# A change to a kernel

A Trainium2 kernel in raw Bass. Each change is traced through the code before it is run; then its result is given, and at the end why.

## The inputs

The reference program's inputs, by name, type and shape:

~~~text
L0_attn_x: float32 [16, 512, 256]
L0_attn_norm_scale: float32 [256]
L0_attn_norm_bias: float32 [256]
L0_attn_W_in: float32 [256, 1024]
L0_attn_conv_w: float32 [512, 3]
L0_attn_conv_b: float32 [512]
L0_attn_W_dt: float32 [512, 512]
L0_attn_b_dt: float32 [512]
L0_attn_A_log: float32 [512, 16]
L0_attn_D_param: float32 [512]
L0_attn_W_B: float32 [512, 16]
L0_attn_W_C: float32 [512, 16]
L0_attn_W_out: float32 [512, 256]
L0_ffn_gate_weight: float32 [16, 256]
L0_ffn_e_bias: float32 [16]
L0_ffn_gate_proj: float32 [16, 128, 256]
L0_ffn_up_proj: float32 [16, 128, 256]
L0_ffn_down_proj: float32 [16, 256, 128]
L0_c: float32 [16, 256]
L0_wmod: float32 [256, 1536]
~~~

## The kernel

This version passes the check below. Parts that the changes do not touch are left out, as marked.

~~~python
from contextlib import ExitStack
import concourse.bass as bass
from concourse import mybir
F32 = mybir.dt.float32
BF16 = mybir.dt.bfloat16
ALU = mybir.AluOpType
ACT = mybir.ActivationFunctionType
AX = mybir.AxisListType
P = 128
ENGINES = ("tensor", "vector", "scalar", "gpsimd", "sync")
class Token:
    def __init__(self, engine, part, sem, step):
        self.engine, self.part, self.sem, self.step = engine, part, sem, step
        self.waited = False
        self.count = 0
class Program:
    def __init__(self, nc, sems, dma_sems):
        self.nc, self.sems, self.dma_sems = nc, sems, dma_sems
        self.parts = []
    def begin(self, loop=None):
        self.parts.append({"loop": loop, "queue": {e: [] for e in ENGINES}, "tokens": []})
    def op(self, engine, emit, after=()):
        part = self.parts[-1]
        tok = Token(engine, len(self.parts) - 1, self.sems[engine], 1)
        self._queue(part, engine, emit, after, tok)
        return tok
    def before(self, *names):
        return [Token(n, -1, self.sems.get(n) or self.dma_sems[n], 1) for n in names]
    def dma(self, engine, stream, emit, after=()):
        part = self.parts[-1]
        tok = Token(engine, len(self.parts) - 1, self.dma_sems[stream], 16)
        tok.waited = True
        self._queue(part, engine, emit, after, tok)
        return tok
    def _queue(self, part, engine, emit, after, tok):
        flat = []
        for t in after:
            flat += [t] if isinstance(t, Token) else list(t or ())
        after = flat
        part["queue"][engine].append((emit, after, tok))
        part["tokens"].append(tok)
        for t in after:
            t.waited = True
    def close(self):
        totals = {}
        for part in self.parts:
            last = {}
            for t in part["tokens"]:
                last[t.sem] = t
            for t in last.values():
                t.waited = True
            local = {}
            for t in part["tokens"]:
                if t.waited:
                    local[t.sem] = local.get(t.sem, 0) + t.step
                    t.count = local[t.sem]
            part["base"] = dict(totals)
            part["per_turn"] = local
            turns = 1 if part["loop"] is None else part["loop"][1] - part["loop"][0]
            for s, n in local.items():
                totals[s] = totals.get(s, 0) + n * turns
        self.totals = totals
    def replay(self, eng, engine):
        for index, part in enumerate(self.parts):
            if part["loop"] is None:
                self._run(eng, engine, index, part, None)
            elif part["queue"][engine]:
                with eng.Fori(*part["loop"]) as i:
                    self._run(eng, engine, index, part, i)
    def _run(self, eng, engine, index, part, i):
        seen = {}
        for emit, after, tok in part["queue"][engine]:
# ... lines 73 to 76 left out
            for sem, local in need.items():
# ... lines 78 to 85 left out
                elif value:
                    eng.wait_ge(sem, value)
            made = emit(eng, i)
            if tok.waited:
                made.then_inc(tok.sem, tok.step)
def interleave(*streams):
    done = [0] * len(streams)
    live = list(range(len(streams)))
    while live:
        k = min(live, key=lambda s: (done[s] + 1) / streams[s][1])
        try:
            next(streams[k][0])
            done[k] += 1
        except StopIteration:
            live.remove(k)
def build(nc, d, out):
    NB, T, H = d["L0_attn_x"].shape
    INNER = d["L0_attn_W_dt"].shape[0]
    NS = d["L0_attn_A_log"].shape[1]
    E, I, _ = d["L0_ffn_gate_proj"].shape
    NMOD = 6
    TT, HK, DK = T // P, H // P, INNER // P
    BC = 2 * NS
    SPLIT = 3
    NGRP, GRP = 4, E // 4
    EPS = 1e-5
    NEG = -3.0e38
    UNITS_HALF = NS
    RING, BC_RING = 6, 3
    FULL = P // 4
    assert BC == FULL and I == P and E <= FULL and DK == 4 and TT * H == 2 * T
    ctx = ExitStack()
    with ctx:
        def sb(name, shape, dt=F32):
            return ctx.enter_context(nc.sbuf_tensor(name, shape, dt))
# ... lines 121 to 124 left out
        gate_t = sb("gate_t", [P, E, HK, I])
        up_t = sb("up_t", [P, E, HK, I])
        down_t = sb("down_t", [I, E, H])
        router_t = sb("router_t", [P, HK, E])
        ident = sb("ident", [P, P])
        sel = sb("sel", [SPLIT * FULL, BC, P], BF16)
# ... lines 131 to 139 left out
        minus_half = sb("minus_half", [P, TT])
        xt = sb("xt", [P, TT, H])
        ht = sb("ht", [P, TT, H])
        z = sb("z", [P, TT, H])
        x1 = sb("x1", [P, TT, H])
        xn_t = sb("xn_t", [P, HK, T])
        h2_t = sb("h2_t", [P, HK, T])
        mod_row = sb("mod_row", [P, 4, H])
        gb_row = sb("gb_row", [P, H])
        mod_col = sb("mod_col", [P, 2 * HK])
        xb = sb("xb", [P, DK, T])
        gz = sb("gz", [P, DK, T])
        dt = sb("dt", [P, DK, T])
        dtx = sb("dtx", [P, DK, T])
        unit = sb("unit", [P, RING, 2, T])
        b_bc = sb("b_bc", [P, BC_RING, T])
        c_bc = sb("c_bc", [P, BC_RING, T])
        conv = sb("conv", [P, 2, T])
        tnh = sb("tnh", [P, 2, T])
        bc_stack = sb("bc_stack", [SPLIT * FULL, T], BF16)
        w_stack = sb("w_stack", [SPLIT * FULL, T], BF16)
        rest = sb("rest", [SPLIT * FULL, T])
        second = sb("second", [SPLIT * FULL, T], BF16)
        act = sb("act", [P, 2, T])
        etanh = sb("etanh", [P, T])
        st = sb("st", [P, TT, 6])
        mv = sb("mv", [P, TT, 2])
        ve = sb("ve", [P, TT])
        rstd = sb("rstd", [P, TT])
        st2 = sb("st2", [P, TT, 6])
# ... lines 170 to 191 left out
        r_den = sb("r_den", [P, TT])
        r_rec = sb("r_rec", [P, TT])
        w3 = sb("w3", [P, TT, SPLIT * FULL])
        flat = unit[:, :, :, :].rearrange("p r a t -> p (r a t)")
        wmod = flat[:, 0:2 * NMOD * H].rearrange("p (k n) -> p k n", k=2)
        stage = [flat[:, q * 4 * H:(q + 1) * 4 * H] for q in range(3, 6)]
        c_t = dtx[:, 0, 0:2 * NB].rearrange("p (k b) -> p k b", k=2)
        c_th = dtx[:, 0, 64:64 + 2 * NB].rearrange("p (k b) -> p k b", k=2)
        c_si = dtx[:, 0, 128:128 + 2 * NB].rearrange("p (k b) -> p k b", k=2)
        modr = dt[0:NB, :, :].rearrange("p a t -> p (a t)")
        gabs = gz[0:NB, 0, 0:H]
        gsgn = gz[0:NB, 1, 0:H]
        ybank = ctx.enter_context(nc.psum_tensor("ybank", [P, 2, T], F32))
        mbank = ctx.enter_context(nc.psum_tensor("mbank", [P, 2, T], F32))
        abank = [ctx.enter_context(nc.psum_tensor(f"abank{k}", [P, T], F32)) for k in range(2)]
        wbank = [ctx.enter_context(nc.psum_tensor(f"wbank{k}", [P, T], F32)) for k in range(2)]
        mod_dram = nc.dram_tensor("mod_scratch", (NB, NMOD * H), F32, kind="Internal").ap()
        sems = {e: ctx.enter_context(nc.semaphore(f"done_{e}")) for e in ENGINES}
        dma_sems = {s: ctx.enter_context(nc.semaphore(f"dma_{s}")) for s in
                    ("weights", "stage0", "stage1", "stage2", "x", "mods", "gb", "cols", "out")}
        pr = Program(nc, sems, dma_sems)
        def pe(emit, *after):
            return pr.op("tensor", emit, after)
        def ve_(emit, *after):
            return pr.op("vector", emit, after)
        def pause(*after):
            ve_(lambda e, i: e.memset(mark[:, :], 0.0), *after)
        def sc(emit, *after):
            return pr.op("scalar", emit, after)
        def po(emit, *after):
            return pr.op("gpsimd", emit, after)
        last = {}
        work = {"turn": 0, "free": [None, None]}
        def fill(matmuls, *after):
            k = work["turn"] % 2
            work["turn"] += 1
            work["k"] = k
            tok = None
            for n, m in enumerate(matmuls):
                waits = (*after, work["free"][k]) if n == 0 else ()
                tok = pe(lambda e, i, m=m, b=wbank[k]: m(e, i, b), *waits)
            return wbank[k], tok
        def freed(tok):
            work["free"][work["k"]] = tok
            return tok
        def setup():
            loads = []
            def load(dst, src):
                loads.append(pr.dma("sync", "weights", lambda e, i: e.dma_start(dst, src)))
            for k in range(2):
# ... lines 242 to 279 left out
            last["halved"] = ve_(lambda e, i: e.tensor_scalar(a_neg[:, :, :], a_neg[:, :, :], -1.0, None, ALU.mult), t)
# ... lines 281 to 311 left out
            for n, (src, dst, split) in enumerate(chunks):
# ... lines 313 to 334 left out
                free[n % 3] = m
        def norm_rows(src, dst, stats, after, free_dst):
            s_, m_, v_, r_ = stats
            toks = [ve_(lambda e, i, t=t: e.bn_stats(s_[:, t, :], src[:, t, :]), after) for t in range(TT)]
            pause(toks[-1])
            toks = [ve_(lambda e, i, t=t: e.bn_aggr(m_[:, t, :], s_[:, t, :])) for t in range(TT)]
            t1 = ve_(lambda e, i: e.tensor_scalar(v_[:, :], m_[:, :, 1], EPS, None, ALU.add), toks[-1])
            t2 = po(lambda e, i: e.tensor_tensor(r_[:, :], v_[:, :], minus_half[:, :], ALU.pow), t1, last["const"])
            yield
            for t in range(TT):
                tok = ve_(lambda e, i, t=t: e.tensor_scalar(dst[:, t, :], src[:, t, :], m_[:, t, 0:1], r_[:, t:t + 1],
                                                            ALU.subtract, ALU.mult), t2, free_dst)
            last["normed"] = tok
            yield
        def split3(bank, filled, stack, free_stack):
            a = sc(lambda e, i: e.activation(stack[:, :], bank[0:SPLIT * FULL, :], ACT.Copy), filled, free_stack)
            r = freed(ve_(lambda e, i: e.tensor_tensor(rest[:, :], bank[0:SPLIT * FULL, :], stack[:, :], ALU.subtract),
                          a, last.get("rest")))
            s2 = sc(lambda e, i: e.activation(second[:, :], rest[:, :], ACT.Copy), r)
            p1 = sc(lambda e, i: e.activation(stack[FULL:2 * FULL, :], second[FULL:2 * FULL, :], ACT.Copy), s2)
            r2 = po(lambda e, i: e.tensor_tensor(rest[2 * FULL:, :], rest[2 * FULL:, :], second[2 * FULL:, :],
                                                 ALU.subtract), s2)
            done = sc(lambda e, i: e.activation(stack[2 * FULL:, :], rest[2 * FULL:, :], ACT.Copy), r2, p1)
            last["rest"] = done
            return done
        def front():
            x_in, mods = d["L0_attn_x"], mod_dram
            row = lambda i: 0 if i is None else i
            def x_row(i):
                v = x_in.rearrange("b (t p) h -> p b t h", p=P)
                return v[:, bass.ds(row(i), 1), :, :].rearrange("p b t h -> p (b t) h")
            def mod_slice(i, a, b):
                return mods[bass.ds(row(i), 1), a:b]
# ... lines 368 to 374 left out
            t = po(lambda e, i: e.tensor_tensor(ht[:, :, :], ht[:, :, :], bcast(1), ALU.mult), last["normed"], md)
            t = po(lambda e, i: e.tensor_tensor(ht[:, :, :], ht[:, :, :], bcast(0), ALU.add), t)
            last["h"] = t
            yield
            yield from norm_rows(ht, z, (st, mv, ve, rstd), t, last.get("z_read"))
            normed = last["normed"]
            for k in range(HK):
                bank, m = fill([lambda e, i, b, t=t_, k=k: e.transpose(
                    b[:, t * P:(t + 1) * P], z[:, t, k * P:(k + 1) * P], ident[:, :]) for t_ in range(TT)],
                    normed, last["ident"])
                last["z_read"] = m
                xn = freed(sc(lambda e, i, k=k, bank=bank: e.activation(
                    xn_t[:, k, :], bank[:, :], ACT.Identity, bias=n_bias[:, k:k + 1], scale=n_scale[:, k:k + 1]),
                    m, last.get("xn_read")))
                yield
            for m_ in range(2 * DK):
                bank, m = fill([lambda e, i, b, k=k, m_=m_: e.matmul(
                    b[:, :], w_in[:, k, m_ * P:(m_ + 1) * P], xn_t[:, k, :], start=k == 0, stop=k == HK - 1)
                    for k in range(HK)], xn)
                last["xn_read"] = m
                if m_ < DK:
                    q, cv, th = m_, conv[:, m_ % 2, :], tnh[:, m_ % 2, :]
                    t0 = sc(lambda e, i, q=q, cv=cv, bank=bank: e.activation(
                        cv, bank[:, :], ACT.Identity, bias=conv_b[:, q:q + 1], scale=conv_w[:, q, 1:2]),
                        m, last.get(f"conv{q % 2}"), last["halved"])
                    t0 = ve_(lambda e, i, q=q, cv=cv, bank=bank: e.scalar_tensor_tensor(
                        out=cv[:, 1:T], in0=bank[:, 0:T - 1], scalar=conv_w[:, q, 0:1], in1=cv[:, 1:T],
                        op0=ALU.mult, op1=ALU.add), t0, last["halved"])
                    t0 = freed(ve_(lambda e, i, q=q, cv=cv, bank=bank: e.scalar_tensor_tensor(
                        out=cv[:, 0:T - 1], in0=bank[:, 1:T], scalar=conv_w[:, q, 2:3], in1=cv[:, 0:T - 1],
                        op0=ALU.mult, op1=ALU.add), t0))
                    t1 = sc(lambda e, i, cv=cv, th=th: e.activation(th, cv, ACT.Tanh), t0, last.get(f"tnh{q % 2}"))
                    t1 = ve_(lambda e, i, q=q, cv=cv, th=th: e.scalar_tensor_tensor(
                        out=xb[:, q, :], in0=th, scalar=1.0, in1=cv, op0=ALU.add, op1=ALU.mult), t1)
                    last[f"conv{q % 2}"] = last[f"tnh{q % 2}"] = last["xb"] = t1
                else:
                    q, th = m_ - DK, tnh[:, m_ % 2, :]
# ... lines 412 to 434 left out
            last["dt"] = t2
            last["dtx"] = po(lambda e, i: e.tensor_tensor(dtx[:, :, :], dt[:, :, :], xb[:, :, :], ALU.mult), t2, last["xb"])
            yield
        def scan():
            NU = 2 * UNITS_HALF
            u_done, b_done, c_done, scan_done, g_done, add_done, sum_done = {}, {}, {}, {}, {}, {}, {}
            def broadcast(k):
                n, s = k % NS, k % BC_RING
                for rowi, dst, made, free in ((n, b_bc, b_done, u_done.get(k - BC_RING)),
                                              (NS + n, c_bc, c_done, g_done.get(k - BC_RING))):
                    free = free or last.get("bring")
                    bank, m = fill([lambda e, i, b, rowi=rowi: e.matmul(
                        b[:, :], sel[:, rowi, :], bc_stack[:, :], start=True, stop=True)], last["bc"], last["sel"])
                    last["bc_read"] = m
                    made[k] = freed(sc(lambda e, i, dst=dst, s=s, bank=bank: e.activation(
                        dst[:, s, :], bank[:, :], ACT.Copy), m, free))
            def drive(k):
                q, r, s = k // NS, k % RING, k % BC_RING
                u_done[k] = po(lambda e, i: e.tensor_tensor(
                    unit[:, r, :, :], dtx[:, 2 * q:2 * q + 2, :], b_bc[:, s:s + 1, :].to_broadcast([P, 2, T]), ALU.mult),
                    b_done[k], last["dtx"], sum_done.get(k // 2 - RING // 2) or last.get("sums"))
            def recur(k):
                q, n, r = k // NS, k % NS, k % RING
                for a in range(2):
                    ex = sc(lambda e, i, a=a: e.activation(
                        abank[a][:, :], dt[:, 2 * q + a, :], ACT.Exp, scale=a_neg[:, 2 * q + a, n:n + 1]),
                        last["dt"], scan_done.get((k - 1, a)) or last.get("scans"))
                    scan_done[k, a] = ve_(lambda e, i, a=a: e.tensor_tensor_scan(
                        unit[:, r, a, :], abank[a][:, :], unit[:, r, a, :], 0.0, ALU.mult, ALU.add), ex, u_done[k])
                last["dtexp"] = ex
            def times_c(k):
                r, s = k % RING, k % BC_RING
                g_done[k] = ve_(lambda e, i: e.tensor_tensor(
                    unit[:, r, :, :], unit[:, r, :, :], c_bc[:, s:s + 1, :].to_broadcast([P, 2, T]), ALU.mult),
                    scan_done[k, 1], c_done[k])
            def add_pair(k):
                q, p = k // NS, k // 2
                r0, r1 = (k - 1) % RING, k % RING
                add_done[p] = po(lambda e, i: e.tensor_tensor(
                    unit[:, r0, :, :], unit[:, r0, :, :], unit[:, r1, :, :], ALU.add), g_done[k])
                first, final = k % NS == 1, k % NS == NS - 1
                for a in range(2):
                    sum_done[p] = pe(lambda e, i, a=a: e.matmul(
                        ybank[:, a, :], ident[:, :], unit[:, r0, a, :], start=first, stop=final),
                        add_done[p], last.get("y_read") if first else None)
            def finish(q):
                s = sum_done[(q + 1) * NS // 2 - 1]
                for a in range(2):
                    m = 2 * q + a
                    t0 = ve_(lambda e, i, a=a, m=m: e.scalar_tensor_tensor(
                        out=xb[:, m, :], in0=xb[:, m, :], scalar=d_par[:, m:m + 1], in1=ybank[:, a, :],
                        op0=ALU.mult, op1=ALU.add), s)
                    last["y_read"] = t0
                    last["y2"] = ve_(lambda e, i, m=m: e.tensor_tensor(
                        dt[:, m, :], xb[:, m, :], gz[:, m, :], ALU.mult), t0, last["dtexp"])
            broadcast(0)
            broadcast(1)
            drive(0)
            yield
            for k in range(NU):
                if k + 2 < NU:
                    broadcast(k + 2)
                if k + 1 < NU:
                    drive(k + 1)
                recur(k)
                if k >= 1:
                    times_c(k - 1)
                if k >= 2 and k % 2 == 0:
                    add_pair(k - 1)
                if k == NS + 1:
                    pass
                if k == NS:
                    finish(0)
                yield
            times_c(NU - 1)
            add_pair(NU - 1)
            finish(1)
            last["bring"] = g_done[NU - 1]
            last["scans"] = scan_done[NU - 1, 1]
            last["sums"] = sum_done[NU // 2 - 1]
            last["dtx_read"] = u_done[NU - 1]
            yield
        def project():
            out_t = None
            for t in range(TT):
                for k in range(DK):
                    out_t = pe(lambda e, i, t=t, k=k: e.matmul(
                        ybank[:, :, :].rearrange("p a n -> p (a n)")[:, t * H:(t + 1) * H],
                        dt[:, k, t * P:(t + 1) * P], w_out[:, k, :],
                        start=(k == 0 and t % 2 == 0), stop=(k == DK - 1), skip_group_check=True),
                        last["y2"], last["y_read"], last["halved"])
            last["y2_read"] = out_t
            yb = ybank[:, :, :].rearrange("p a (t h) -> p (a t) h", h=H)
            t0 = ve_(lambda e, i: e.tensor_tensor(ht[:, :, :], yb, ht[:, :, :], ALU.add), out_t, last["h"])
            last["y_read"] = t0
            t0 = po(lambda e, i: e.tensor_tensor(ht[:, :, :], ht[:, :, :],
                                                 mod_row[:, 2:3, :].to_broadcast([P, TT, H]), ALU.mult), t0)
            last["x1"] = po(lambda e, i: e.tensor_tensor(x1[:, :, :], xt[:, :, :], ht[:, :, :], ALU.add),
                            t0, last.get("moe_add"))
            yield
        def route(shift):
            row = lambda i: (NB - 1) if i is None else i - shift
            src = lambda i, a, b: mod_dram[bass.ds(row(i), 1), a:b]
            gb = pr.dma("sync", "gb", lambda e, i: e.dma_start(
# ... lines 539 to 608 left out
            last["w3_read"] = m
            last["w"] = split3(bank, m, w_stack, last.get("w_read"))
            yield
        def experts(shift):
            row = lambda i: (NB - 1) if i is None else i - shift
            mb = mbank[:, :, :].rearrange("p a n -> p (a n)")
            a_done = {}
            def down(e_, tiles):
                for t in tiles:
                    last["down"] = pe(lambda e, i, t=t: e.matmul(
                        mb[:, t * H:(t + 1) * H], act[:, e_ % 2, t * P:(t + 1) * P], down_t[:, e_, :],
                        start=(e_ == 0 and t % 2 == 0), stop=(e_ == E - 1), skip_group_check=True),
                        a_done[e_], last.get("moe_read"))
            down_done = {}
            for e_ in range(E):
                a = act[:, e_ % 2, :]
                bank, m = fill([lambda e, i, b, k=k: e.matmul(
                    b[:, :], gate_t[:, e_, k, :], h2_t[:, k, :], start=k == 0, stop=k == HK - 1)
                    for k in range(HK)], last["h2"])
                t0 = sc(lambda e, i, bank=bank: e.activation(etanh[:, :], bank[:, :], ACT.Tanh, scale=0.5),
                        m, last.get("etanh_read"))
                t1 = freed(ve_(lambda e, i, a=a, bank=bank: e.scalar_tensor_tensor(
                    out=a, in0=etanh[:, :], scalar=1.0, in1=bank[:, :], op0=ALU.add, op1=ALU.mult),
                    t0, down_done.get(e_ - 2) or last.get("down")))
                last["etanh_read"] = t1
                if e_:
                    down(e_ - 1, (0, 1))
                yield
                bank, m = fill([lambda e, i, b, k=k: e.matmul(
                    b[:, :], up_t[:, e_, k, :], h2_t[:, k, :], start=k == 0, stop=k == HK - 1)
                    for k in range(HK)])
                last["h2_read"] = m
                t1 = freed(ve_(lambda e, i, a=a, bank=bank: e.tensor_tensor(a, a, bank[:, :], ALU.mult), m, t1))
                if e_:
                    down(e_ - 1, (2, 3))
                    down_done[e_ - 1] = last["down"]
                yield
                bank, m = fill([lambda e, i, b: e.matmul(
                    b[:, :], sel[:, e_, :], w_stack[:, :], start=True, stop=True)], last["w"])
                last["w_read"] = m
                a_done[e_] = freed(ve_(lambda e, i, a=a, bank=bank: e.tensor_tensor(a, a, bank[:, :], ALU.mult), m, t1))
                yield
            down(E - 1, (0, 1, 2, 3))
            mo = mbank[:, :, :].rearrange("p a (t h) -> p (a t) h", h=H)
            t0 = ve_(lambda e, i: e.tensor_tensor(z2[:, :, :], mo, gb_row[:, :].rearrange(
                "p (a h) -> p a h", a=1).to_broadcast([P, TT, H]), ALU.mult), last["down"], last["gb"],
                last["z2_read"], last.get("out"))
            last["moe_read"] = last["gb_read"] = t0
            t0 = po(lambda e, i: e.tensor_tensor(z2[:, :, :], z2[:, :, :], x1[:, :, :], ALU.add), t0)
            last["moe_add"] = t0
            last["out"] = last["z2_read"] = pr.dma("sync", "out", lambda e, i: e.dma_start(
                out.rearrange("b (t p) h -> p b t h", p=P)[:, bass.ds(row(i), 1), :, :].rearrange(
                    "p b t h -> p (b t) h"), z2[:, :, :]), [t0])
            yield
        z2 = sb("z2", [P, TT, H])
        F, R, S, M = 21, 10, 34, 49
        pr.begin()
        setup()
        for g in (front, scan, project):
            for _ in g():
                pass
        if work["turn"] % 2:
            work["turn"] += 1
        pr.begin(loop=(1, NB))
        turn0 = work["turn"]
        work["free"] = [pr.before("scalar", "vector")] * 2
        for name in ("ident", "sel", "const", "mod", "halved"):
            last[name] = None
        for name, who in (("h2_read", "tensor"), ("w_read", "tensor"), ("down", "tensor"), ("w3_read", "tensor"),
                          ("moe_read", "vector"), ("gb_read", "vector"), ("etanh_read", "vector"),
                          ("h2", "scalar"), ("moe_add", "gpsimd"), ("z2_read", "out"), ("out", "out")):
            last[name] = pr.before(who)
        interleave((front(), F), (route(1), R))
        interleave((scan(), S), (experts(1), M))
        for _ in project():
            pass
        work["turn"] += (work["turn"] - turn0) % 2
        assert (work["turn"] - turn0) % 2 == 0, "the work banks take turns evenly in the loop"
        pr.begin()
        for g in (route(0), experts(0)):
            for _ in g:
                pass
        pr.close()
        ctx.enter_context(nc.allow_non_contiguous_dma(reason="small vectors onto partitions"))
        block = ctx.enter_context(nc.Block())
        @block.tensor
        def _(eng):
            pr.replay(eng, "tensor")
        @block.vector
        def _(eng):
            pr.replay(eng, "vector")
        @block.scalar
        def _(eng):
            pr.replay(eng, "scalar")
        @block.gpsimd
        def _(eng):
            pr.replay(eng, "gpsimd")
        @block.sync
        def _(eng):
            pr.replay(eng, "sync")
            eng.wait_ge(dma_sems["out"], pr.totals[dma_sems["out"]])
_INS = ['L0_attn_x', 'L0_attn_norm_scale', 'L0_attn_norm_bias', 'L0_attn_W_in', 'L0_attn_conv_w', 'L0_attn_conv_b',
        'L0_attn_W_dt', 'L0_attn_b_dt', 'L0_attn_A_log', 'L0_attn_D_param', 'L0_attn_W_B', 'L0_attn_W_C',
        'L0_attn_W_out', 'L0_ffn_gate_weight', 'L0_ffn_e_bias', 'L0_ffn_gate_proj', 'L0_ffn_up_proj',
        'L0_ffn_down_proj', 'L0_c', 'L0_wmod']
def kernel(**inputs):
# ... lines 715 to 720 left out
    for name in _INS:
        a = _np.ascontiguousarray(inputs[name])
        arrays[f"in_{name}_dram"] = a
        aps[name] = nc.dram_tensor(f"in_{name}_dram", a.shape, _mybir.dt.from_np(a.dtype), kind="ExternalInput").ap()
    shape = inputs["L0_attn_x"].shape
    out = nc.dram_tensor("out_0_dram", shape, _mybir.dt.float32, kind="ExternalOutput").ap()
# ... lines 727 to 730 left out
~~~

## The check

Each version is built for the chip and then run in the instruction-level simulator with its race detector on. The run must end, and the outputs must be finite and agree with the reference within bounds. A version can fail by a data race, a semaphore race, a deadlock, NaN or inf, wrong values, a read of memory that it has not written, or a refusal by the build. The simulator fills memory that was never written with NaN and refuses most reads of bytes that still belong to an earlier tile.

## Change 1, to the kernel above

~~~diff
--- before.py
+++ after.py
@@ -33,10 +33,7 @@
         self._queue(part, engine, emit, after, tok)
         return tok
     def _queue(self, part, engine, emit, after, tok):
-        flat = []
-        for t in after:
-            flat += [t] if isinstance(t, Token) else list(t or ())
-        after = flat
+        after = flat(after)
         part["queue"][engine].append((emit, after, tok))
         part["tokens"].append(tok)
         for t in after:
@@ -88,6 +85,10 @@
             made = emit(eng, i)
             if tok.waited:
                 made.then_inc(tok.sem, tok.step)
+def flat(tokens):
+    if isinstance(tokens, Token):
+        return [tokens]
+    return [t for x in tokens or () for t in flat(x)]
 def interleave(*streams):
     done = [0] * len(streams)
     live = list(range(len(streams)))
@@ -111,7 +112,8 @@
     EPS = 1e-5
     NEG = -3.0e38
     UNITS_HALF = NS
-    RING, BC_RING = 6, 3
+    RING, BC_RING, MOE_RING = 8, 4, 4
+    HT = T // 2
     FULL = P // 4
     assert BC == FULL and I == P and E <= FULL and DK == 4 and TT * H == 2 * T
     ctx = ExitStack()
@@ -140,9 +142,7 @@
         minus_half = sb("minus_half", [P, TT])
         xt = sb("xt", [P, TT, H])
         ht = sb("ht", [P, TT, H])
-        z = sb("z", [P, TT, H])
         x1 = sb("x1", [P, TT, H])
-        xn_t = sb("xn_t", [P, HK, T])
         h2_t = sb("h2_t", [P, HK, T])
         mod_row = sb("mod_row", [P, 4, H])
         gb_row = sb("gb_row", [P, H])
@@ -154,14 +154,15 @@
         unit = sb("unit", [P, RING, 2, T])
         b_bc = sb("b_bc", [P, BC_RING, T])
         c_bc = sb("c_bc", [P, BC_RING, T])
-        conv = sb("conv", [P, 2, T])
-        tnh = sb("tnh", [P, 2, T])
+        conv, tnh, xn_t = unit[:, 0, :, :], unit[:, 1, :, :], unit[:, 3, :, :]
+        z = unit[:, 2, :, :].rearrange("p a t -> p (a t)").rearrange("p (t h) -> p t h", h=H)
         bc_stack = sb("bc_stack", [SPLIT * FULL, T], BF16)
         w_stack = sb("w_stack", [SPLIT * FULL, T], BF16)
         rest = sb("rest", [SPLIT * FULL, T])
         second = sb("second", [SPLIT * FULL, T], BF16)
-        act = sb("act", [P, 2, T])
-        etanh = sb("etanh", [P, T])
+        act = sb("act", [P, MOE_RING, HT])
+        etanh = sb("etanh", [P, 2, HT])
+        w_all = sb("w_all", [P, 2, HT])
         st = sb("st", [P, TT, 6])
         mv = sb("mv", [P, TT, 2])
         ve = sb("ve", [P, TT])
@@ -192,9 +193,9 @@
         r_den = sb("r_den", [P, TT])
         r_rec = sb("r_rec", [P, TT])
         w3 = sb("w3", [P, TT, SPLIT * FULL])
-        flat = unit[:, :, :, :].rearrange("p r a t -> p (r a t)")
-        wmod = flat[:, 0:2 * NMOD * H].rearrange("p (k n) -> p k n", k=2)
-        stage = [flat[:, q * 4 * H:(q + 1) * 4 * H] for q in range(3, 6)]
+        ring = unit[:, :, :, :].rearrange("p r a t -> p (r a t)")
+        wmod = ring[:, 0:2 * NMOD * H].rearrange("p (k n) -> p k n", k=2)
+        stage = [ring[:, q * 4 * H:(q + 1) * 4 * H] for q in range(3, 6)]
         c_t = dtx[:, 0, 0:2 * NB].rearrange("p (k b) -> p k b", k=2)
         c_th = dtx[:, 0, 64:64 + 2 * NB].rearrange("p (k b) -> p k b", k=2)
         c_si = dtx[:, 0, 128:128 + 2 * NB].rearrange("p (k b) -> p k b", k=2)
@@ -202,9 +203,9 @@
         gabs = gz[0:NB, 0, 0:H]
         gsgn = gz[0:NB, 1, 0:H]
         ybank = ctx.enter_context(nc.psum_tensor("ybank", [P, 2, T], F32))
-        mbank = ctx.enter_context(nc.psum_tensor("mbank", [P, 2, T], F32))
+        mbank = ctx.enter_context(nc.psum_tensor("mbank", [P, T], F32))
         abank = [ctx.enter_context(nc.psum_tensor(f"abank{k}", [P, T], F32)) for k in range(2)]
-        wbank = [ctx.enter_context(nc.psum_tensor(f"wbank{k}", [P, T], F32)) for k in range(2)]
+        wbank = [ctx.enter_context(nc.psum_tensor(f"wbank{k}", [P, T], F32)) for k in range(3)]
         mod_dram = nc.dram_tensor("mod_scratch", (NB, NMOD * H), F32, kind="Internal").ap()
         sems = {e: ctx.enter_context(nc.semaphore(f"done_{e}")) for e in ENGINES}
         dma_sems = {s: ctx.enter_context(nc.semaphore(f"dma_{s}")) for s in
@@ -221,18 +222,20 @@
         def po(emit, *after):
             return pr.op("gpsimd", emit, after)
         last = {}
-        work = {"turn": 0, "free": [None, None]}
-        def fill(matmuls, *after):
-            k = work["turn"] % 2
-            work["turn"] += 1
+        rings = {"wide": (0, 1, 2), "experts": (0, 1), "rows": (2,)}
+        work = {"turn": 0, "free": [None] * 3, "k": 0}
+        def fill(matmuls, *after, ring="wide"):
+            banks = rings[ring]
+            k = banks[work["turn"] % len(banks)]
+            work["turn"] += len(banks) > 1
             work["k"] = k
             tok = None
             for n, m in enumerate(matmuls):
                 waits = (*after, work["free"][k]) if n == 0 else ()
                 tok = pe(lambda e, i, m=m, b=wbank[k]: m(e, i, b), *waits)
             return wbank[k], tok
-        def freed(tok):
-            work["free"][work["k"]] = tok
+        def freed(tok, k=None):
+            work["free"][work["k"] if k is None else k] = tok
             return tok
         def setup():
             loads = []
@@ -358,6 +361,7 @@
             last["rest"] = done
             return done
         def front():
+            work["turn"] = 0
             x_in, mods = d["L0_attn_x"], mod_dram
             row = lambda i: 0 if i is None else i
             def x_row(i):
@@ -376,7 +380,7 @@
             t = po(lambda e, i: e.tensor_tensor(ht[:, :, :], ht[:, :, :], bcast(0), ALU.add), t)
             last["h"] = t
             yield
-            yield from norm_rows(ht, z, (st, mv, ve, rstd), t, last.get("z_read"))
+            yield from norm_rows(ht, z, (st, mv, ve, rstd), t, (last.get("z_read"), last.get("sums")))
             normed = last["normed"]
             for k in range(HK):
                 bank, m = fill([lambda e, i, b, t=t_, k=k: e.transpose(
@@ -385,7 +389,7 @@
                 last["z_read"] = m
                 xn = freed(sc(lambda e, i, k=k, bank=bank: e.activation(
                     xn_t[:, k, :], bank[:, :], ACT.Identity, bias=n_bias[:, k:k + 1], scale=n_scale[:, k:k + 1]),
-                    m, last.get("xn_read")))
+                    m, last.get("xn_read"), last.get("sums")))
                 yield
             for m_ in range(2 * DK):
                 bank, m = fill([lambda e, i, b, k=k, m_=m_: e.matmul(
@@ -396,14 +400,14 @@
                     q, cv, th = m_, conv[:, m_ % 2, :], tnh[:, m_ % 2, :]
                     t0 = sc(lambda e, i, q=q, cv=cv, bank=bank: e.activation(
                         cv, bank[:, :], ACT.Identity, bias=conv_b[:, q:q + 1], scale=conv_w[:, q, 1:2]),
-                        m, last.get(f"conv{q % 2}"), last["halved"])
+                        m, last.get(f"conv{q % 2}"), last["halved"], last.get("sums"))
                     t0 = ve_(lambda e, i, q=q, cv=cv, bank=bank: e.scalar_tensor_tensor(
                         out=cv[:, 1:T], in0=bank[:, 0:T - 1], scalar=conv_w[:, q, 0:1], in1=cv[:, 1:T],
                         op0=ALU.mult, op1=ALU.add), t0, last["halved"])
                     t0 = freed(ve_(lambda e, i, q=q, cv=cv, bank=bank: e.scalar_tensor_tensor(
                         out=cv[:, 0:T - 1], in0=bank[:, 1:T], scalar=conv_w[:, q, 2:3], in1=cv[:, 0:T - 1],
                         op0=ALU.mult, op1=ALU.add), t0))
-                    t1 = sc(lambda e, i, cv=cv, th=th: e.activation(th, cv, ACT.Tanh), t0, last.get(f"tnh{q % 2}"))
+                    t1 = sc(lambda e, i, cv=cv, th=th: e.activation(th, cv, ACT.Tanh), t0, last.get(f"tnh{q % 2}"), last.get("sums"))
                     t1 = ve_(lambda e, i, q=q, cv=cv, th=th: e.scalar_tensor_tensor(
                         out=xb[:, q, :], in0=th, scalar=1.0, in1=cv, op0=ALU.add, op1=ALU.mult), t1)
                     last[f"conv{q % 2}"] = last[f"tnh{q % 2}"] = last["xb"] = t1
@@ -435,24 +439,30 @@
             last["dt"] = t2
             last["dtx"] = po(lambda e, i: e.tensor_tensor(dtx[:, :, :], dt[:, :, :], xb[:, :, :], ALU.mult), t2, last["xb"])
             yield
-        def scan():
+        def scan(experts=None):
             NU = 2 * UNITS_HALF
+            work["turn"] = 0
             u_done, b_done, c_done, scan_done, g_done, add_done, sum_done = {}, {}, {}, {}, {}, {}, {}
-            def broadcast(k):
+            def broadcast(k, part):
+                if k >= NU:
+                    return
                 n, s = k % NS, k % BC_RING
-                for rowi, dst, made, free in ((n, b_bc, b_done, u_done.get(k - BC_RING)),
-                                              (NS + n, c_bc, c_done, g_done.get(k - BC_RING))):
-                    free = free or last.get("bring")
-                    bank, m = fill([lambda e, i, b, rowi=rowi: e.matmul(
-                        b[:, :], sel[:, rowi, :], bc_stack[:, :], start=True, stop=True)], last["bc"], last["sel"])
-                    last["bc_read"] = m
-                    made[k] = freed(sc(lambda e, i, dst=dst, s=s, bank=bank: e.activation(
-                        dst[:, s, :], bank[:, :], ACT.Copy), m, free))
+                rowi, dst, made, free = ((n, b_bc, b_done, u_done.get(k - BC_RING)),
+                                         (NS + n, c_bc, c_done, g_done.get(k - BC_RING)))[part]
+                free = free or last.get("bring")
+                bank, m = fill([lambda e, i, b: e.matmul(
+                    b[:, :], sel[:, rowi, :], bc_stack[:, :], start=True, stop=True)], last["bc"], last["sel"],
+                    ring="rows")
+                last["bc_read"] = m
+                made[k] = freed(sc(lambda e, i: e.activation(dst[:, s, :], bank[:, :], ACT.Copy), m, free))
             def drive(k):
+                if k >= NU:
+                    return
                 q, r, s = k // NS, k % RING, k % BC_RING
                 u_done[k] = po(lambda e, i: e.tensor_tensor(
                     unit[:, r, :, :], dtx[:, 2 * q:2 * q + 2, :], b_bc[:, s:s + 1, :].to_broadcast([P, 2, T]), ALU.mult),
-                    b_done[k], last["dtx"], sum_done.get(k // 2 - RING // 2) or last.get("sums"))
+                    b_done[k], last["dtx"], sum_done.get(k // 2 - RING // 2) or last.get("sums"),
+                    last["tnh0"], last["tnh1"])
             def recur(k):
                 q, n, r = k // NS, k % NS, k % RING
                 for a in range(2):
@@ -463,20 +473,28 @@
                         unit[:, r, a, :], abank[a][:, :], unit[:, r, a, :], 0.0, ALU.mult, ALU.add), ex, u_done[k])
                 last["dtexp"] = ex
             def times_c(k):
+                if not 0 <= k < NU:
+                    return
                 r, s = k % RING, k % BC_RING
                 g_done[k] = ve_(lambda e, i: e.tensor_tensor(
                     unit[:, r, :, :], unit[:, r, :, :], c_bc[:, s:s + 1, :].to_broadcast([P, 2, T]), ALU.mult),
                     scan_done[k, 1], c_done[k])
             def add_pair(k):
-                q, p = k // NS, k // 2
                 r0, r1 = (k - 1) % RING, k % RING
-                add_done[p] = po(lambda e, i: e.tensor_tensor(
-                    unit[:, r0, :, :], unit[:, r0, :, :], unit[:, r1, :, :], ALU.add), g_done[k])
+                if k % 2 and 0 <= k < NU:
+                    add_done[k // 2] = po(lambda e, i: e.tensor_tensor(
+                        unit[:, r0, :, :], unit[:, r0, :, :], unit[:, r1, :, :], ALU.add), g_done[k])
+            def sum_pair(k):
+                if not (k % 2 and 0 <= k < NU):
+                    return
+                p, r0 = k // 2, (k - 1) % RING
                 first, final = k % NS == 1, k % NS == NS - 1
                 for a in range(2):
                     sum_done[p] = pe(lambda e, i, a=a: e.matmul(
                         ybank[:, a, :], ident[:, :], unit[:, r0, a, :], start=first, stop=final),
                         add_done[p], last.get("y_read") if first else None)
+                if final:
+                    finish(k // NS)
             def finish(q):
                 s = sum_done[(q + 1) * NS // 2 - 1]
                 for a in range(2):
@@ -487,33 +505,35 @@
                     last["y_read"] = t0
                     last["y2"] = ve_(lambda e, i, m=m: e.tensor_tensor(
                         dt[:, m, :], xb[:, m, :], gz[:, m, :], ALU.mult), t0, last["dtexp"])
-            broadcast(0)
-            broadcast(1)
+            for k in range(3):
+                broadcast(k, 0)
+                broadcast(k, 1)
             drive(0)
-            yield
-            for k in range(NU):
-                if k + 2 < NU:
-                    broadcast(k + 2)
-                if k + 1 < NU:
-                    drive(k + 1)
-                recur(k)
-                if k >= 1:
-                    times_c(k - 1)
-                if k >= 2 and k % 2 == 0:
-                    add_pair(k - 1)
-                if k == NS + 1:
-                    pass
-                if k == NS:
-                    finish(0)
-                yield
-            times_c(NU - 1)
-            add_pair(NU - 1)
-            finish(1)
+            drive(1)
+            if experts:
+                experts.weigh(0)
+            for k in range(NU + 4):
+                if k < NU:
+                    recur(k)
+                times_c(k - 1)
+                broadcast(k + 3, 0)
+                if experts:
+                    experts.scale(k - 1)
+                    experts.products(k)
+                broadcast(k + 3, 1)
+                if experts:
+                    experts.gate(k)
+                    experts.down(k - 1)
+                    experts.weigh(k + 1)
+                if experts:
+                    experts.combine(k)
+                add_pair(k - 2)
+                drive(k + 2)
+                sum_pair(k - 3)
             last["bring"] = g_done[NU - 1]
             last["scans"] = scan_done[NU - 1, 1]
             last["sums"] = sum_done[NU // 2 - 1]
             last["dtx_read"] = u_done[NU - 1]
-            yield
         def project():
             out_t = None
             for t in range(TT):
@@ -531,7 +551,6 @@
                                                  mod_row[:, 2:3, :].to_broadcast([P, TT, H]), ALU.mult), t0)
             last["x1"] = po(lambda e, i: e.tensor_tensor(x1[:, :, :], xt[:, :, :], ht[:, :, :], ALU.add),
                             t0, last.get("moe_add"))
-            yield
         def route(shift):
             row = lambda i: (NB - 1) if i is None else i - shift
             src = lambda i, a, b: mod_dram[bass.ds(row(i), 1), a:b]
@@ -609,85 +628,109 @@
             last["w3_read"] = m
             last["w"] = split3(bank, m, w_stack, last.get("w_read"))
             yield
-        def experts(shift):
-            row = lambda i: (NB - 1) if i is None else i - shift
-            mb = mbank[:, :, :].rearrange("p a n -> p (a n)")
-            a_done = {}
-            def down(e_, tiles):
-                for t in tiles:
-                    last["down"] = pe(lambda e, i, t=t: e.matmul(
-                        mb[:, t * H:(t + 1) * H], act[:, e_ % 2, t * P:(t + 1) * P], down_t[:, e_, :],
-                        start=(e_ == 0 and t % 2 == 0), stop=(e_ == E - 1), skip_group_check=True),
-                        a_done[e_], last.get("moe_read"))
-            down_done = {}
-            for e_ in range(E):
-                a = act[:, e_ % 2, :]
-                bank, m = fill([lambda e, i, b, k=k: e.matmul(
-                    b[:, :], gate_t[:, e_, k, :], h2_t[:, k, :], start=k == 0, stop=k == HK - 1)
-                    for k in range(HK)], last["h2"])
-                t0 = sc(lambda e, i, bank=bank: e.activation(etanh[:, :], bank[:, :], ACT.Tanh, scale=0.5),
-                        m, last.get("etanh_read"))
-                t1 = freed(ve_(lambda e, i, a=a, bank=bank: e.scalar_tensor_tensor(
-                    out=a, in0=etanh[:, :], scalar=1.0, in1=bank[:, :], op0=ALU.add, op1=ALU.mult),
-                    t0, down_done.get(e_ - 2) or last.get("down")))
-                last["etanh_read"] = t1
-                if e_:
-                    down(e_ - 1, (0, 1))
-                yield
-                bank, m = fill([lambda e, i, b, k=k: e.matmul(
-                    b[:, :], up_t[:, e_, k, :], h2_t[:, k, :], start=k == 0, stop=k == HK - 1)
-                    for k in range(HK)])
+        class Experts:
+            def __init__(self, shift):
+                self.row = lambda i: (NB - 1) if i is None else i - shift
+                self.up, self.act, self.w, self.downs, self.bank = {}, {}, {}, {}, {}
+            def ok(self, s):
+                return 0 <= s < 2 * E
+            def weigh(self, s):
+                if not self.ok(s):
+                    return
+                e_, h = s % E, s // E
+                bank, m = fill([lambda e, i, b: e.matmul(
+                    b[:, 0:HT], sel[:, e_, :], w_stack[:, h * HT:(h + 1) * HT], start=True, stop=True)], last["w"],
+                    ring="rows")
+                last["w_read"] = m
+                self.w[s] = freed(sc(lambda e, i: e.activation(w_all[:, s % 2, :], bank[:, 0:HT], ACT.Copy), m,
+                                     self.act.get(s - 2) or last.get("act")))
+            def products(self, s):
+                if not self.ok(s):
+                    return
+                e_, x = s % E, slice(s // E * HT, (s // E + 1) * HT)
+                bank, m = fill([lambda e, i, b, k=k, c=c, w=w: e.matmul(
+                    b[:, c * HT:(c + 1) * HT], w[:, e_, k, :], h2_t[:, k, x], start=k == 0, stop=k == HK - 1)
+                    for c, w in enumerate((gate_t, up_t)) for k in range(HK)], last["h2"], ring="experts")
                 last["h2_read"] = m
-                t1 = freed(ve_(lambda e, i, a=a, bank=bank: e.tensor_tensor(a, a, bank[:, :], ALU.mult), m, t1))
-                if e_:
-                    down(e_ - 1, (2, 3))
-                    down_done[e_ - 1] = last["down"]
-                yield
-                bank, m = fill([lambda e, i, b: e.matmul(
-                    b[:, :], sel[:, e_, :], w_stack[:, :], start=True, stop=True)], last["w"])
-                last["w_read"] = m
-                a_done[e_] = freed(ve_(lambda e, i, a=a, bank=bank: e.tensor_tensor(a, a, bank[:, :], ALU.mult), m, t1))
-                yield
-            down(E - 1, (0, 1, 2, 3))
-            mo = mbank[:, :, :].rearrange("p a (t h) -> p (a t) h", h=H)
-            t0 = ve_(lambda e, i: e.tensor_tensor(z2[:, :, :], mo, gb_row[:, :].rearrange(
-                "p (a h) -> p a h", a=1).to_broadcast([P, TT, H]), ALU.mult), last["down"], last["gb"],
-                last["z2_read"], last.get("out"))
-            last["moe_read"] = last["gb_read"] = t0
-            t0 = po(lambda e, i: e.tensor_tensor(z2[:, :, :], z2[:, :, :], x1[:, :, :], ALU.add), t0)
-            last["moe_add"] = t0
-            last["out"] = last["z2_read"] = pr.dma("sync", "out", lambda e, i: e.dma_start(
-                out.rearrange("b (t p) h -> p b t h", p=P)[:, bass.ds(row(i), 1), :, :].rearrange(
-                    "p b t h -> p (b t) h"), z2[:, :, :]), [t0])
-            yield
+                self.bank[s] = (bank, work["k"], m)
+            def gate(self, s):
+                if not self.ok(s):
+                    return
+                bank, k, m = self.bank[s]
+                self.bank[s] += (sc(lambda e, i: e.activation(etanh[:, s % 2, :], bank[:, 0:HT], ACT.Tanh, scale=0.5),
+                                    m, last.get(f"etanh{s % 2}")),)
+            def combine(self, s):
+                if not self.ok(s):
+                    return
+                bank, k, m, t0 = self.bank[s]
+                a = act[:, s % MOE_RING, :]
+                t1 = ve_(lambda e, i: e.scalar_tensor_tensor(
+                    out=a, in0=etanh[:, s % 2, :], scalar=1.0, in1=bank[:, 0:HT], op0=ALU.add, op1=ALU.mult),
+                    t0, self.downs.get(s - MOE_RING) or last.get("down"))
+                last[f"etanh{s % 2}"] = t1
+                self.up[s] = freed(ve_(lambda e, i: e.tensor_tensor(a, a, bank[:, HT:2 * HT], ALU.mult), t1), k)
+            def scale(self, s):
+                if not self.ok(s):
+                    return
+                a = act[:, s % MOE_RING, :]
+                self.act[s] = ve_(lambda e, i: e.tensor_tensor(a, a, w_all[:, s % 2, :], ALU.mult),
+                                  self.up[s], self.w[s])
+                last["act"] = self.act[s]
+            def down(self, s):
+                if not self.ok(s):
+                    return
+                e_, h = s % E, s // E
+                for t in range(TT // 2):
+                    last["down"] = self.downs[s] = pe(lambda e, i, t=t: e.matmul(
+                        mbank[:, t * H:(t + 1) * H], act[:, s % MOE_RING, t * P:(t + 1) * P], down_t[:, e_, :],
+                        start=(e_ == 0 and t == 0), stop=(e_ == E - 1), skip_group_check=True),
+                        self.act[s], last.get("moe_read"))
+                if e_ == E - 1:
+                    self.finish(h)
+            def finish(self, h):
+                tiles = slice(h * TT // 2, (h + 1) * TT // 2)
+                mo = mbank[:, :].rearrange("p (t h) -> p t h", h=H)
+                t0 = ve_(lambda e, i: e.tensor_tensor(z2[:, tiles, :], mo, gb_row[:, :].rearrange(
+                    "p (a h) -> p a h", a=1).to_broadcast([P, TT // 2, H]), ALU.mult), last["down"], last["gb"],
+                    last["z2_read"], last.get("out"))
+                last["moe_read"] = last["gb_read"] = t0
+                t0 = po(lambda e, i: e.tensor_tensor(z2[:, tiles, :], z2[:, tiles, :], x1[:, tiles, :], ALU.add), t0)
+                last["moe_add"] = t0
+                if h == 1:
+                    last["out"] = last["z2_read"] = pr.dma("sync", "out", lambda e, i: e.dma_start(
+                        out.rearrange("b (t p) h -> p b t h", p=P)[:, bass.ds(self.row(i), 1), :, :].rearrange(
+                            "p b t h -> p (b t) h"), z2[:, :, :]), [t0])
         z2 = sb("z2", [P, TT, H])
-        F, R, S, M = 21, 10, 34, 49
         pr.begin()
         setup()
-        for g in (front, scan, project):
-            for _ in g():
-                pass
-        if work["turn"] % 2:
-            work["turn"] += 1
+        for _ in front():
+            pass
+        scan()
+        project()
         pr.begin(loop=(1, NB))
-        turn0 = work["turn"]
-        work["free"] = [pr.before("scalar", "vector")] * 2
+        work["free"] = [pr.before("scalar", "vector")] * 3
         for name in ("ident", "sel", "const", "mod", "halved"):
             last[name] = None
         for name, who in (("h2_read", "tensor"), ("w_read", "tensor"), ("down", "tensor"), ("w3_read", "tensor"),
-                          ("moe_read", "vector"), ("gb_read", "vector"), ("etanh_read", "vector"),
+                          ("moe_read", "vector"), ("gb_read", "vector"), ("etanh0", "vector"), ("etanh1", "vector"),
+                          ("act", "vector"),
                           ("h2", "scalar"), ("moe_add", "gpsimd"), ("z2_read", "out"), ("out", "out")):
             last[name] = pr.before(who)
-        interleave((front(), F), (route(1), R))
-        interleave((scan(), S), (experts(1), M))
-        for _ in project():
+        interleave((front(), 21), (route(1), 10))
+        scan(Experts(1))
+        project()
+        pr.begin()
+        for _ in route(0):
             pass
-        work["turn"] += (work["turn"] - turn0) % 2
-        assert (work["turn"] - turn0) % 2 == 0, "the work banks take turns evenly in the loop"
-        pr.begin()
-        for g in (route(0), experts(0)):
-            for _ in g:
-                pass
+        last_row = Experts(0)
+        last_row.weigh(0)
+        for s in range(2 * E + 1):
+            last_row.scale(s - 1)
+            last_row.products(s)
+            last_row.gate(s)
+            last_row.combine(s)
+            last_row.down(s - 1)
+            last_row.weigh(s + 1)
         pr.close()
         ctx.enter_context(nc.allow_non_contiguous_dma(reason="small vectors onto partitions"))
         block = ctx.enter_context(nc.Block())
~~~

### Trace

1. The diff in order.
 - `_queue` calls a recursive module-level `flat`; the AP formerly named `flat` becomes `ring`.
 - `RING` 6→8, `BC_RING` 3→4, `MOE_RING` 4, `HT = T // 2`.
 - `z`, `xn_t`, `conv`, `tnh` become views of `unit` slots 2, 3, 0, 1. `act` is four half-width slots, `etanh` two, and `w_all` is new.
 - `mbank` shrinks to one bank; `wbank` grows to three. `fill` takes a ring name; `freed` takes an optional bank.
 - `front` adds `sums` waits. `scan` gets a new schedule and calls expert stages. `project` loses its yield.
 - `Experts` replaces `experts`, working in token halves. The driver drops the parity padding.

2. Sizes. `TT * H == 2 * T` with `TT = T/128` gives H = 256, HK = 2. A [P, T] bank of 2 KiB suggests T = 512, TT = 4. The old counts S = 34 and M = 49 match NU = 32 (NS = 16) and E = 16. SBUF per partition: four 4 KiB tensors go (−16); `unit` adds 8, `b_bc` and `c_bc` 4, `w_all` 2, while `act` and `etanh` keep their size. Net −2 KiB. PSUM: 2 + 1 + 2 + 3 = 8 banks, exactly full.

3. `flat`. Does the nested tuple `(last.get("z_read"), last.get("sums"))` inside `after` survive? The function recurses, turns None into an empty list, and flattens the lists from `before`. No printed line still uses the old AP name.

4. Prologue aliasing. `wmod` covers slots 0–2 and `stage` slots 3–5. Can `front` overwrite setup data still in use? `z` is written after `t2`, which follows `ht` updates waiting on `md`, the modulation rows. Setup's reads of `stage` end in `free[n % 3] = m`; the lines between are left out. If those readers run on PE, vector or Pool, the chain to `xn_t` crosses each of these queues after setup: Pool `pow`, vector `z`, PE transposes, then the scalar write. The Trainium skill's TensorE page states that matmuls start and complete in program order, so the transpose token covers earlier PE reads. The printed lines show no gap.

5. Loop aliasing. The first writes of `z`, `xn_t`, `conv` and `tnh` all wait on `sums`, the PE token of the last pair. In the loop it is a token of an earlier part. `_run` is partly hidden, but `z_read` is carried the same way and `before` tokens have count 0, consistent with waiting for the whole earlier total. `sum_done[15]` follows `add_done[15]`, which follows `g_done[31]`, so Pool, vector and PE reads of all slots are behind it. In the other direction `drive` waits on `dtx`, `tnh0` and `tnh1`. The transposes that read `z` and the W_in matmuls that read `xn_t` precede the tanh results and `dt` along the PE queue.

6. Scan, first trips. Before the loop: broadcasts 0, 1, 2 and drives 0, 1. Trip 0: `recur(0)`, `broadcast(3)` into slot 3 with `bring` as release, `drive(2)` with `b_done[2]` present. Trip 1: `times_c(0)` precedes `broadcast(4, 1)`, which wants slot 0 and finds `g_done[0]`; the b half finds `u_done[0]`. Both keys exist.

7. Scan, ring of eight. Trip 6: `drive(8)` takes slot 0 and asks for `sum_done[0]`, made by `sum_pair(1)` on trip 4. `drive(9)` also asks for 0; its slot 1 was read by the Pool add before that sum. Trip 8: `drive(10)` asks for `sum_done[1]`, made on trip 6. Could a missing key fall back silently to `sums`? Only for k < 8, where that is the right token.

8. Scan, middle and end. `sum_pair(15)` is on trip 18 and calls `finish(0)`; `sum_pair(17)` on trip 20 has `first` and waits on `y_read` from it. Unit 31: `times_c` on trip 32, `add_pair` on 33, `sum_pair` and `finish(1)` on 34; the range ends at 35. `finish(0)` overwrites `dt[:, 0:2]` after `dtexp` from `recur(18)`, later on scalar than the exps of units 0–15.

9. Banks. `scan` resets `turn`; "experts" alternates 0, 1 and "rows" leaves `turn` alone. `products(s + 2)` waits on `free[s % 2]`, set by `combine(s)` with the explicit k. That release follows the scalar tanh and both vector reads. `broadcast` and `weigh` each pair `fill` with `freed` at once, so bank 2 is serialized. `front` and `route` share `turn` while interleaved, and release is kept per bank; route's pairing is partly hidden.

10. Does the second `start` in `products` destroy the gate product? Order is c = 0: k = 0, 1, then c = 1: k = 0, 1. The second start comes after gate's group has stopped. The PSUM page of the Trainium skill says `first_mm` clears bits, not data, over the bank, so columns 0:256 keep their finished sums. `gate` waits for the last matmul, so no engine reads while PE writes that bank.

11. `mbank`: tile 0 of expert 0 starts and clears the bits; tile 1 overwrites on clear bits; later experts accumulate. `down(15)` on trip 16 calls `finish(0)`; `down(16)` on trip 17 waits on the new `moe_read`. Columns are 2 × 256 = 512, one bank.

12. Expert rings. `weigh(k + 1)` follows `scale(k - 1)`, so `w_all` slot reuse finds `act[s - 2]`. `scale(s)` has `up[s]` and `w[s]` from earlier trips. `combine(s)` waits on `downs[s - 4]`, made on trip s − 3. For s < 4, `last["down"]` is the prior total or a later PE token. `etanh` slots wait on the combine two back. Same-engine vector dependencies carry waits: `up` on t1, `scale` on `up`. s = 31 finishes on trip 32, within 36; the epilogue loop reaches 32.

13. Output. `z2` halves are written after `z2_read` and `out`; the DMA leaves only at h == 1, after the second Pool add, which queues behind the first. `x1` is rewritten in `project` after `moe_add`.

14. Is a cycle possible? Every printed wait names a token made earlier in emission order or in an earlier turn or part, so in-order queues always advance. `scan` and `project` have no yield left and are called plainly; closures bind per call.

15. Weighing. The riskiest new access is `front` writing through slots the scan and setup also use. It is closed in the loop by the `sums` waits and `last["tnh0"], last["tnh1"]` in `drive`, and in the prologue by the chain of step 4. No printed line gives a fault. The forecast is a pass, with residual risk in the hidden lines of setup, route and `_run`.

Verdict before the run: it passes the check (chance of passing: 85 in 100).

### Result

The version passed the check.

## Why change 1 passed

A near version failed with a data race:

~~~text
RaceCondition: Single-core race (core 0)
WRITE(c_bc) without proper synchronization with prior op READ(c_bc) which is DVE instruction #79, but this WRITE is only synchronized with DVE instructions through #76.
Prior Instruction I-1798 : DVE TensorTensor wait:S[done_vector]>=53 out=[dt.float32@unit_set:[[8192, 128], [1, 1024]]] in=[dt.float32@unit_set:[[8192, 128], [1, 1024]], dt.float32@c_bc_set:[[2048, 128], [0, 2], [1, 512]]] op=AluOpType.mult 
Current Instruction I-3584 : ACT Activation wait:S[done_tensor]>=52 out=[dt.float32@c_bc_set:[[2048, 128], [1, 512]]] in=[dt.float32@wbank2_set:[[512, 128], [1, 512]], 0, 1, 0] func=ActivationFunctionType.Copy  update:S[done_scalar]++1
~~~

From that version to this one:

~~~diff
--- before.py
+++ after.py
@@ -516,4 +516,5 @@
                 if k < NU:
                     recur(k)
+                times_c(k - 1)
                 broadcast(k + 3, 0)
                 if experts:
@@ -525,5 +526,4 @@
                     experts.down(k - 1)
                     experts.weigh(k + 1)
-                times_c(k - 1)
                 if experts:
                     experts.combine(k)
~~~

The easiest place to break was the reuse of a `c_bc` slot. `broadcast(k + 3, 1)` writes slot (k + 3) % 4, which is slot (k − 1) % 4, the one that `times_c(k - 1)` reads. Its release is looked up while the program is recorded: `g_done.get(k - BC_RING)`, called with k + 3, asks for `g_done[k - 1]`. If the key is absent, `free = free or last.get("bring")` silently takes an older token, or None before the loop. The rule comes from the code: the reader must be emitted before the writer that looks up its token.

Here `times_c(k - 1)` stands directly after `recur(k)` and ahead of both broadcasts. On trip 1, `times_c(0)` sets `g_done[0]`, and `broadcast(4, 1)` then finds it.

The near version emitted `times_c(k - 1)` after `experts.weigh(k + 1)`, hence after `broadcast(k + 3, 1)`. The lookup missed on every trip from 1 to 28. The message names the pair: DVE TensorTensor I-1798 reads `c_bc`, and ACT Activation I-3584 writes it, ordered only through DVE #76 and not #79. I-3584 shows a wait on `done_tensor` alone, which fits a release of None, so likely the scan before the loop. The b half was safe, since `drive(k - 1)` is emitted earlier either way.

The trace in hindsight. The forecast was right. Step 6 decided it: it placed `times_c(0)` before `broadcast(4, 1)` and found the key `g_done[0]`, exactly the order that the near version lacks. Step 15 ranked the `unit` aliasing as riskiest instead; that is a ranking, and the aliasing also held in the run. Step 4 rested on left-out setup lines, step 5 on the partly hidden `_run` and `front`, step 9 on the partly hidden route. The pass settles those doubts for this check only; no chip run is shown. The message's 2048 and 8192 row lengths confirm T = 512 with rings of four and eight.

To carry over. When a release token is fetched with `.get()` and a fallback while the program is recorded, and a schedule is reordered, check for each ring slot that the old reader is emitted before the new writer looks up its token.
